# A change to a kernel

A Trainium2 kernel in raw Bass. Each change is traced through the code before it is run; then its result is given, and at the end why.

## The inputs

From the reference program:

~~~python
kernel_name = 'mk_flamingo_gated_d1_seqx_r8_9ce867'
~~~

The reference program's inputs, by name, type and shape:

~~~text
x: float32 [16, 64, 128]
ctx_1024: float32 [16, 64, 128]
mask_BxS2_bf0: bool [16, 64]
g_xattn: float32 [1]
g_ffn: float32 [1]
L0_xattn_Wq: float32 [128, 128]
L0_xattn_bq: float32 [128]
L0_xattn_Wkv: float32 [128, 256]
L0_xattn_bkv: float32 [256]
L0_xattn_Wout: float32 [128, 128]
L0_xattn_bout: float32 [128]
L0_ffn_router_w: float32 [128, 8]
L0_ffn_router_b: float32 [8]
L0_ffn_w_c_fc: float32 [8, 128, 512]
L0_ffn_b_c_fc: float32 [8, 1, 512]
L0_ffn_w_gate: float32 [8, 128, 512]
L0_ffn_b_gate: float32 [8, 1, 512]
L0_ffn_w_c_proj: float32 [8, 512, 128]
L0_ffn_b_c_proj: float32 [8, 1, 128]
~~~

## The kernel

This version passes the check below. Parts that the changes do not touch are left out, as marked.

~~~python
from contextlib import ExitStack
import concourse.bass as bass
from concourse import mybir
F32 = mybir.dt.float32
BF16 = mybir.dt.bfloat16
U8 = mybir.dt.uint8
U32 = mybir.dt.uint32
ALU = mybir.AluOpType
ACT = mybir.ActivationFunctionType
AX_X = mybir.AxisListType.X
EPS = 1e-5
MASKED = -1.0e30
LOAD_FACTOR = 1.2
TOP_K = 2
def gated_attention_moe(nc, x, ctx_in, mask, g_xattn, g_ffn, wq, bq, wkv, bkv, wout, bout,
                        router_w, router_b, w_fc, b_fc, w_gate, b_gate, w_proj, b_proj, out):
    B, T, C = x.shape
    E = router_w.shape[1]
    F = w_fc.shape[2]
    H = 16
    D = C // H
    CAP = int(LOAD_FACTOR * TOP_K * T // E)
    P = 2 * T
    NP = B // 2
    HALF = C // 2
    HH = H // 2
    FC = F // 128
    SLOTS = 2 * CAP
    PS = E * SLOTS
    ES = B * CAP
    GROUPS = [(0, 3), (3, 3), (6, 2)]
    GW = 3 * SLOTS
    SCALE = float(D) ** -0.5
    assert P == 128 and C == 128 and D == 8 and NP == 8 and E == 8
    with ExitStack() as stack:
        def sb(name, shape, dt=F32):
            return stack.enter_context(nc.sbuf_tensor(name, shape, dt))
        def ps(name, shape):
            return stack.enter_context(nc.psum_tensor(name, shape, F32))
        def sem(name):
            return stack.enter_context(nc.semaphore(name))
# ... lines 42 to 60 left out
        rb_bc = sb("rb_bc", [P, E])
        mask_nat = sb("mask_nat", [P, NP, T], U8)
        mask_u8 = sb("mask_u8", [64, NP, T], U8)
        penalty = sb("penalty", [64, NP, T], BF16)
        batch_row = sb("batch_row", [64, P], BF16)
# ... lines 66 to 78 left out
        before = sb("before", [P, P], BF16)
# ... lines 80 to 93 left out
        qbd = sb("qbd", [P, 2, NP, 2, T])
# ... lines 95 to 108 left out
        lg = sb("lg", [P, NP, E])
        mx = sb("mx", [P, NP, 8])
        ix = sb("ix", [P, NP, 8], U32)
# ... lines 112 to 128 left out
        oT = kflat[:, 3 * NP * P:3 * NP * (P + GW)].rearrange("p (g n w) -> p g n w", g=3, n=NP)
        xe = vbd[:, 0:E * NP * SLOTS].rearrange("p (e n s) -> p e n s", e=E, n=NP)
        hs = sb("hs", [128, 2, ES])
        hg = sb("hg", [128, 2, ES])
        z = sb("z", [128, 3, ES])
        osl = sb("osl", [128, 2, 4, C])
        fin = c_sb
        pS = [ps(f"pS{r}", [128, 1024]) for r in range(2)]
        pT2 = ps("pT2", [128, 1024])
        p6 = ps("p6", [128, 512])
        p7 = ps("p7", [128, 512])
        OS_PS = [pT2[:, 512:1024]] * 5 + [pS[0][:, 0:512]]
        LATE = 5
        BANKS = [pS[0][:, 0:512], pS[0][:, 512:1024], pS[1][:, 0:512], pS[1][:, 512:1024]]
        X2T_PS = [p6[:, 2 * P:3 * P]] * LATE + [BANKS[p % 2][:, 0:P] for p in range(LATE, NP)]
        LG_PS = [p7[:, C:C + E]] * LATE + [BANKS[2][:, k * E:(k + 1) * E] for k in range(NP - LATE)]
        O_PS = [p6[:, 0:2 * P]] * (NP - 1) + [BANKS[3][:, 0:2 * P]]
        Y_PS = [p7[:, 0:C]] * (NP - 1) + [BANKS[2][:, 0:C]]
        IDLE = pT2[:, 512:1024]
        COUNT_PS = [pT2[:, 0:512], BANKS[0]]
        XE_PS = [pT2[:, 0:512], BANKS[3], p6[:, :], p7[:, :], BANKS[1], BANKS[2], BANKS[0], BANKS[3]]
        ld_x = [sem(f"ld_x{h}") for h in range(2)]
        ld_ctx = [sem(f"ld_ctx{h}") for h in range(2)]
        ld_wq = sem("ld_wq")
        ld_wkv = sem("ld_wkv")
        ld_bias = sem("ld_bias")
        ld_gate = sem("ld_gate")
        ld_mask = sem("ld_mask")
        ld_wout = sem("ld_wout")
        ld_router = sem("ld_router")
        bT_ps = sem("bT_ps")
        bT_ready = sem("bT_ready")
        ld_exp = [sem(f"ld_exp{e}") for e in range(E)]
        st_out = sem("st_out")
        pool_chain = sem("pool_chain")
        dve_chain = sem("dve_chain")
        c_ident = sem("c_ident")
        c_head = sem("c_head")
# ... lines 167 to 190 left out
        s_ps = sem("s_ps")
        shifted = sem("shifted")
# ... lines 193 to 197 left out
        lg_read = sem("lg_read")
# ... lines 199 to 202 left out
        pT_ps = sem("pT_ps")
# ... lines 204 to 207 left out
        x2_ready = sem("x2_ready")
        xb_ready = sem("xb_ready")
        tg_ready = sem("tg_ready")
        xn2_ready = sem("xn2_ready")
        rstd2_late = sem("rstd2_late")
        xn2_late = sem("xn2_late")
        x2T_ps = sem("x2T_ps")
        x2T_ready = sem("x2T_ready")
        lg_ps = sem("lg_ps")
# ... lines 217 to 239 left out
        XH = NP // 2
        ks_v = ks[:, :].rearrange("p (f g x) -> p f g x", f=2, g=2)
        kbd_v = kbd[:, :, :].rearrange("p h (f g x) -> p h f g x", f=2, g=2)
        def row(v):
            return v.rearrange("(o c) -> o c", o=1)
        def link(eng, chain, count, ins):
            count[0] += 1
            ins.then_inc(chain, 1)
            eng.wait_ge(chain, count[0])
        block = stack.enter_context(nc.Block())
        @block.sync
        def _(sp):
# ... lines 252 to 267 left out
            sp.dma_start(wout_sb[:, :], wout).then_inc(ld_wout, 16)
            sp.dma_start(bout_bc[:, :], row(bout).broadcast_to([P, C])).then_inc(ld_gate, 16)
            sp.dma_start(gx[:, :], row(g_xattn).broadcast_to([P, 1])).then_inc(ld_gate, 16)
            sp.dma_start(gf[:, :], row(g_ffn).broadcast_to([P, 1])).then_inc(ld_gate, 16)
            sp.dma_start(rw_sb[:, :], router_w).then_inc(ld_router, 16)
            sp.dma_start(rb_bc[:, :], row(router_b).broadcast_to([P, E])).then_inc(ld_router, 16)
            for e in range(E):
                sp.dma_start(wfc_sb[:, e, :], w_fc[e]).then_inc(ld_exp[e], 16)
# ... lines 276 to 282 left out
        def _(pool):
            n = [0]
            g = nc.gpsimd
            def then(ins):
                link(pool, pool_chain, n, ins)
            then(g.memset(ident[:, :], 0.0))
# ... lines 289 to 297 left out
            g.memset(mhalf[:, :], -0.5).then_inc(c_head, 1)
            g.memset(vbd[:, 0:B * HH * 16], 0.0).then_inc(c_zero, 1)
            for h in range(2):
                lo, hi = h * XH, (h + 1) * XH
                pool.wait_ge(var_ready, h + 1)
                then(g.tensor_scalar(veps[:, lo:hi], mv[:, lo:hi, 1], EPS, None, ALU.add))
                g.tensor_tensor(rstd[:, lo:hi], veps[:, lo:hi], mhalf[:, lo:hi], ALU.pow).then_inc(rstd_ready, 1)
            g.memset(vbd[:, B * HH * 16:], 0.0).then_inc(c_zero, 1)
            then(g.memset(batch_row[:, :], 0.0))
            g.memset(batch_row[0:1, 0:T], 1.0).then_inc(c_pair, 1)
            pool.wait_ge(c_pair, 1)
            g.memset(batch_row[32:33, T:P], 1.0).then_inc(c_pair, 1)
            pool.wait_ge(c_pair, 2)
            then(g.memset(ones_q[:, :, :], 0.0))
# ... lines 312 to 322 left out
            then(g.memset(before[:, :], 1.0))
            then(g.affine_select(out=before[:, :], in_=before[:, :], compare_op=ALU.is_gt, fill=0.0,
                                 base=0, pattern=[[1, P]], channel_multiplier=-1))
            g.memset(before[0:T, T:P], 0.0).then_inc(c_route, 1)
            pool.wait_ge(c_route, 1)
            then(g.memset(same[:, :], 1.0))
            g.memset(same[0:T, T:P], 0.0).then_inc(c_route, 1)
            pool.wait_ge(c_route, 2)
            g.memset(same[T:P, 0:T], 0.0).then_inc(c_route, 1)
            pool.wait_ge(c_route, 3)
            g.iota(iota_e[:, :], [[1, E]], base=0, channel_multiplier=0,
                   allow_small_or_imprecise_dtypes=True).then_inc(c_route, 1)
            g.iota(iota_s[:, :], [[1, CAP]], base=1, channel_multiplier=0,
                   allow_small_or_imprecise_dtypes=True).then_inc(c_route, 1)
            pool.wait_ge(bias_y_ready, 1)
            pool.wait_ge(tg_ready, 1)
            then(g.tensor_scalar(tb[:, :], bias_y[:, :], tgx[:, 0:1], None, ALU.mult))
            g.tensor_tensor(xb[:, :, :], xt[:, :, :], tb[:, :].unsqueeze(1).broadcast_to([P, NP, C]),
                            ALU.add).then_inc(xb_ready, 1)
            g.memset(disp[:, :, :], 0.0).then_inc(disp_zero, 1)
            g.memset(coll[:, :, :], 0.0).then_inc(disp_zero, 1)
            for p in range(NP):
                pool.wait_ge(x2_stats, p + 1)
                then(g.tensor_scalar(veps2[:, p:p + 1], mv2[:, p, 1:2], EPS, None, ALU.add))
                power = g.tensor_tensor(rstd2[:, p:p + 1], veps2[:, p:p + 1], mhalf[:, p:p + 1], ALU.pow)
                if p < LATE:
                    then(power)
                    g.tensor_scalar(xn2[:, p, :], x2[:, p, :], mv2[:, p, 0:1], rstd2[:, p:p + 1],
                                    ALU.subtract, ALU.mult).then_inc(xn2_ready, 1)
                else:
                    power.then_inc(rstd2_late, 1)
            for a in range(2):
                pool.wait_ge(slot_ready, a + 1)
                q = slice(64 * a, 64 * a + 64)
                cv = coll[q, :, :].rearrange("p n (e a s) -> p (n e) a s", a=2, s=CAP)[:, :, a, :]
                pv = pw[q, :, :].rearrange("p n e -> p (n e)").unsqueeze(2).broadcast_to([T, NP * E, CAP])
                g.tensor_tensor(cv, cv, pv, ALU.mult).then_inc(coll_ready, 1)
                pool.wait_ge(coll_ready, a + 1)
        @block.tensor
        def _(pe):
            mm = nc.tensor.matmul
            def keep_busy(bank, times):
                for _ in range(times):
                    mm(bank[:, 0:128], ident[:, :], ident[:, :], start=True, stop=True)
            pe.wait_ge(c_ident, 1)
            keep_busy(BANKS[1], 7)
            for h in range(2):
                pe.wait_ge(ld_ctx[h], 16)
                for j in range(XH):
                    last = nc.tensor.transpose(pT2[:, 512 * h + 128 * j:512 * h + 128 * j + 128],
                                               c_sb[:, h * XH + j, :], ident[:, :])
                last.then_inc(cT_ps, 1)
                keep_busy(BANKS[1], 2)
            pe.wait_ge(cT_ready, 2)
            pe.wait_ge(ld_wkv, 16)
            cTv = cT[:, :].rearrange("c (n a j) -> c a n j", a=2, j=T)
            for f in range(2):
                for a in range(2):
                    last = mm(BANKS[2 + f][64 * a:64 * a + 64, :], wkv_sb[:, HALF * f:HALF * f + HALF],
                              cTv[:, a], start=True, stop=True, tile_position=(0, 64 * a))
                last.then_inc(k_ps, 1)
            pe.wait_ge(ld_bias, 16 * 6)
            nc.tensor.transpose(BANKS[0][:, 0:77], b_rows[:, :], ident[0:77, 0:77]).then_inc(bT_ps, 1)
            for h in range(2):
                pe.wait_ge(xn_ready, h + 1)
                for j in range(XH):
                    last = nc.tensor.transpose(pT2[:, 512 * h + 128 * j:512 * h + 128 * j + 128],
                                               xn[:, h * XH + j, :], ident[:, :])
                last.then_inc(xT_ps, 1)
            keep_busy(BANKS[1], 2)
            pe.wait_ge(xT_ready, 2)
            pe.wait_ge(ld_wq, 16)
            xTv = xnT[:, :].rearrange("c (n a j) -> c a n j", a=2, j=T)
            for f in range(2):
                for a in range(2):
                    last = mm((p6, p7)[f][64 * a:64 * a + 64, :], wq_sb[:, HALF * f:HALF * f + HALF],
                              xTv[:, a], start=True, stop=True, tile_position=(0, 64 * a))
                last.then_inc(q_ps, 1)
            kv = kbd[:, :, :].rearrange("p h (f n j) -> p f n h j", f=2, n=NP)
            def scores(p):
                if p >= 2:
                    pe.wait_ge(shifted, p - 1)
                if p == NP // 2:
                    pe.wait_ge(qbd_ready_dve, 4)
                    pe.wait_ge(qbd_ready_act, 4)
                    pe.wait_ge(kbd_ready_act, 7)
                    pe.wait_ge(kbd_ready_pool, 4)
                for f in range(2):
                    bank = pS[p % 2][:, 512 * f:512 * f + 512]
                    mm(bank, batch_row[:, :], penalty[:, p, :].unsqueeze(1).broadcast_to([64, HH, T]),
                       start=True, stop=False)
                    last = mm(bank, qbd[:, f, p, :, :].rearrange("p a i -> p (a i)"), kv[:, f, p],
                              start=False, stop=True)
                last.then_inc(s_ps, 1)
            def transpose_probs(p):
                pe.wait_ge(exped, p + 1)
                for h in range(2):
                    if p == 0:
                        pe.wait_ge(v_ready, 8)
                    else:
                        pe.wait_ge(pT_ready, 2 * (p - 1) + h + 1)
                    for m in range(4 * h, 4 * h + 4):
                        last = nc.tensor.transpose(
                            pT2[:, 128 * m:128 * m + 128],
                            pm[:, p % 2, 2 * m:2 * m + 2, :].rearrange("p h j -> p (h j)"), ident[:, :])
                    last.then_inc(pT_ps, 1)
            def weighted_values(p):
                pe.wait_ge(pT_ready, 2 * (p + 1))
# ... lines 431 to 436 left out
                for a in range(2):
                    for q in range(2):
                        for r in range(4):
                            at = (2 * p + a) * 256 + 64 * r + 32 * q
                            m = 2 * r + q
                            last = mm(O_PS[p][32 * r:32 * r + 32, a * T:(a + 1) * T], vbd[:, at:at + 32],
                                      pT[:, p % 2, m * 128 + a * T:m * 128 + (a + 1) * T],
                                      start=(q == 0), stop=(q == 1), tile_position=(0, 32 * r))
                for q in range(2):
                    for r in range(4):
                        m = 2 * r + q
                        last = mm(O_PS[p][32 * r:32 * r + 32, P:2 * P], ones_q[:, q, :],
                                  pT[:, p % 2, m * 128:m * 128 + 128],
                                  start=(q == 0), stop=(q == 1), tile_position=(0, 32 * r))
                last.then_inc(o_ps, 1)
            def turn_x2(p):
                if p < LATE:
                    pe.wait_ge(aT_ready, p + 3)
                    pe.wait_ge(xn2_ready, p + 1)
                else:
                    if p >= LATE + 2:
                        pe.wait_ge(x2T_ready, p - 1)
                    pe.wait_ge(xn2_late, p + 1 - LATE)
                nc.tensor.transpose(X2T_PS[p], xn2[:, p, :], ident[:, :]).then_inc(x2T_ps, 1)
            def logits(p):
                pe.wait_ge(x2T_ready, p + 1)
                if p < LATE:
                    pe.wait_ge(x2_ready, p + 3)
                else:
                    pe.wait_ge(x2_ready, NP)
                if 1 <= p < LATE:
                    pe.wait_ge(lg_read, p)
                mm(LG_PS[p], xn2T[:, p, :], rw_sb[:, :], start=True, stop=True).then_inc(lg_ps, 1)
            def project(p):
                pe.wait_ge(aT_ready, p + 1)
                if 1 <= p < NP - 1:
                    pe.wait_ge(x2_ready, p)
                if 3 <= p < NP - 1:
                    pe.wait_ge(lg_read, p - 2)
                mm(Y_PS[p], aT[:, p % 2, :], wout_sb[:, :], start=True, stop=True).then_inc(y_ps, 1)
            def values(t):
                for b in range(8 * t, 8 * t + 8):
                    for s in range(2):
                        last = mm(pT2[64 * s:64 * s + 64, b * 64:b * 64 + 64],
                                  cT[:, b * T:(b + 1) * T], wv[:, s], start=True, stop=True,
                                  tile_position=(0, 64 * s))
                last.then_inc(v_ps, 1)
            wv = wkv_sb[:, C:2 * C].rearrange("c (m s d) -> c s m d", s=2, d=D)
            values(0)
            pe.wait_ge(c_pair, 2)
            pe.wait_ge(pen_ready, 2)
            pe.wait_ge(bT_ready, 1)
            pe.wait_ge(qbd_ready_dve, 2)
            pe.wait_ge(qbd_ready_act, 2)
            pe.wait_ge(kbd_ready_act, 3)
            pe.wait_ge(kbd_ready_dve, 5)
            scores(0)
            values(1)
            scores(1)
            pe.wait_ge(qbd_ready_act, 4)
            pe.wait_ge(bvm_ready, 1)
            pe.wait_ge(ld_wout, 16)
            mm(p7[:, 0:C], bvm[:, :], wout_sb[:, :], start=True, stop=True).then_inc(bvy_ps, 1)
            pe.wait_ge(c_quarter, 4)
            pe.wait_ge(ld_router, 32)
            for p in range(NP + 1):
                if p >= 6:
                    logits(p - 6)
                if p >= NP - 1:
                    keep_busy(BANKS[1], 2)
                if 1 <= p < NP - 1:
                    scores(p + 1)
                if p >= 1:
                    transpose_probs(p - 1)
                if p >= 3:
                    if p == 3:
                        pe.wait_ge(bias_y_ready, 1)
                    project(p - 3)
                if p >= 5:
                    turn_x2(p - 5)
                if p == NP:
                    keep_busy(BANKS[1], 2)
                if p >= 2:
                    weighted_values(p - 2)
            logits(3)
            weighted_values(NP - 1)
            keep_busy(IDLE, 2)
            project(NP - 2)
            turn_x2(4)
            keep_busy(IDLE, 2)
            project(NP - 1)
            logits(4)
            def counts(g):
                pe.wait_ge(oh_ready, 2 * g + 2)
                pe.wait_ge(c_route, 5)
                first, second = (oh[:, k, g * XH:(g + 1) * XH, :].rearrange("p n e -> p (n e)") for k in range(2))
                w = XH * E
                mm(COUNT_PS[g][:, 0:w], before[:, :], first, start=True, stop=True)
                mm(COUNT_PS[g][:, w:2 * w], before[:, :], second, start=True, stop=False)
                mm(COUNT_PS[g][:, w:2 * w], same[:, :], first, start=False, stop=True).then_inc(pos_ps, 1)
            def dispatch(n):
                pe.wait_ge(disp_ready, (2, 2, 2, 2, 4, 4, 6, 6)[n])
                if n == NP - 1:
                    pe.wait_ge(xe_ready_act, 2)
                mm(XE_PS[n][:, 0:PS], xn2[:, n, :], disp[:, n, :], start=True, stop=True).then_inc(xe_ps, 1)
            turn_x2(5)
            keep_busy(IDLE, 2)
            turn_x2(6)
            counts(0)
            keep_busy(IDLE, 2)
            turn_x2(7)
            keep_busy(IDLE, 2)
            for p in range(LATE, NP):
                logits(p)
            for n in range(XH):
                dispatch(n)
            keep_busy(IDLE, 2)
            counts(1)
            keep_busy(IDLE, 2)
            for n in range(XH, NP):
                dispatch(n)
            keep_busy(IDLE, 3)
            def up(m):
                e, c = divmod(m, FC)
                if m < 2:
                    pe.wait_ge(xe_ready_act, 6)
                    pe.wait_ge(xe_ready_dve, 2)
                else:
                    pe.wait_ge(u_ready, m - 1)
                if c == 0:
                    pe.wait_ge(ld_exp[e], 48)
                rhs = xe[:, e, :, :].rearrange("c n s -> c (n s)")
                mm(pS[m % 2][:, 0:ES], wfc_sb[:, e, 128 * c:128 * c + 128], rhs, start=True, stop=True)
                mm(pS[m % 2][:, 512:512 + ES], wg_sb[:, e, 128 * c:128 * c + 128], rhs,
                   start=True, stop=True).then_inc(hg_ps, 1)
            def down(m):
                e, c = divmod(m, FC)
                pe.wait_ge(z_ready, m + 1)
                if c == 0 and e >= 1:
                    pe.wait_ge(oT_ready, e)
                last = mm(pT2[:, 0:ES], wp_sb[:, e, c, :], z[:, m % 3, :], start=(c == 0), stop=(c == FC - 1))
                if c == FC - 1:
                    last.then_inc(f_ps, 1)
            def turn_coll(i):
                gr, h = divmod(i, 2)
                e0, ne = GROUPS[gr]
                w = ne * SLOTS
                if i >= 1:
                    pe.wait_ge(collT_ready, i)
                for j in range(4):
                    last = nc.tensor.transpose(pT2[0:w, 512 + 128 * j:512 + 128 * j + 128],
                                               coll[:, 4 * h + j, e0 * SLOTS:e0 * SLOTS + w], ident[:, :])
                last.then_inc(cT2_ps, 1)
            def turn_out(i):
                gr, h = divmod(i, 2)
                e0, ne = GROUPS[gr]
                w = ne * SLOTS
                pe.wait_ge(collT_ready, 6)
                if 1 <= i < 5:
                    pe.wait_ge(os_ready, i)
                pe.wait_ge(oT_ready, e0 + ne)
                for j in range(4):
                    last = nc.tensor.transpose(OS_PS[i][0:w, 128 * j:128 * j + 128],
                                               oT[:, gr, 4 * h + j, 0:w], ident[:, :])
                last.then_inc(os_ps, 1)
            def collect(i):
                gr, h = divmod(i, 2)
                w = GROUPS[gr][1] * SLOTS
                pe.wait_ge(os_ready, i + 1)
                for j in range(4):
                    last = mm((p6, p7)[h][:, 128 * j:128 * j + 128], collT[0:w, gr, 4 * h + j, :],
                              osl[0:w, i % 2, j, :], start=(gr == 0 and j == 0), stop=(gr == 2),
                              skip_group_check=True)
                last.then_inc(yf_ps, 1)
            M = E * FC
            extra = {10: lambda: (pe.wait_ge(coll_ready, 2), turn_coll(0)), 11: lambda: turn_coll(1),
# ... lines 613 to 629 left out
        def _(act):
# ... lines 631 to 641 left out
            act.wait_ge(bT_ps, 1)
            sc.activation(bT[:, :], BANKS[0][:, 0:77], ACT.Copy).then_inc(bT_ready, 1)
            act.wait_ge(bT_ready, 1)
            act.wait_ge(k_ps, 1)
            sc.activation(ks[:, 0:512], BANKS[2], ACT.Identity, bias=bk_sb[:, 0:1]).then_inc(k_ready, 1)
            act.wait_ge(xT_ps, 2)
            sc.activation(xnT[:, 512:1024], pT2[:, 512:1024], ACT.Copy).then_inc(xT_ready, 1)
# ... lines 649 to 672 left out
            def later_keys(h):
                sc.activation(kbd_v[:, h, :, 1, :], ks_v[:, :, 1, :], ACT.Copy, scale=hmask[:, h:h + 1]
                              ).then_inc(kbd_ready_act, 1)
# ... lines 676 to 678 left out
            def exps(p):
                act.wait_ge(shifted, p + 1)
                sc.activation(pm[:, p % 2, :, :], pm[:, p % 2, :, :], ACT.Exp).then_inc(exped, 1)
            def x2T_out(p):
                act.wait_ge(x2T_ps, p + 1)
                sc.activation(xn2T[:, p, :], X2T_PS[p], ACT.Copy).then_inc(x2T_ready, 1)
            def probs_out(p):
                if p >= 2:
                    act.wait_ge(o_ps, p - 1)
                for h in range(2):
                    act.wait_ge(pT_ps, 2 * p + h + 1)
                    sc.activation(pT[:, p % 2, 512 * h:512 * h + 512], pT2[:, 512 * h:512 * h + 512],
                                  ACT.Copy).then_inc(pT_ready, 1)
# ... lines 692 to 701 left out
            def slots_in(n):
                act.wait_ge(xe_ps, n + 1)
                sc.activation(xe[:, :, n, :], XE_PS[n][:, 0:PS].rearrange("c (e s) -> c e s", e=E),
                              ACT.Copy).then_inc(xe_ready_act, 1)
# ... lines 706 to 713 left out
            def hidden(m):
                e, c = divmod(m, FC)
                act.wait_ge(hg_ps, m + 1)
                if m >= 2:
                    act.wait_ge(u_ready, m - 1)
                sc.activation(hs[:, m % 2, :], pS[m % 2][:, 0:ES], ACT.Identity,
                              bias=bfc_sb[:, e, c:c + 1]).then_inc(h_ready, 1)
            def silu(m):
                act.wait_ge(u_ready, m + 1)
                sc.activation(z[:, m % 3, :], hg[:, m % 2, :], ACT.Silu).then_inc(z_ready, 1)
            def expert_out(e):
                gr = min(e // 3, 2)
                k = e - GROUPS[gr][0]
                act.wait_ge(f_ps, e + 1)
                sc.activation(oT[:, gr, :, k * SLOTS:(k + 1) * SLOTS],
                              pT2[:, 0:ES].rearrange("c (n s) -> c n s", n=NP), ACT.Identity,
                              bias=bp_sb[:, e:e + 1]).then_inc(oT_ready, 1)
            M = E * FC
# ... lines 732 to 739 left out
        def _(dve):
            v = nc.vector
            n = [0]
            def then(ins):
                link(dve, dve_chain, n, ins)
            def norm_stats(src, st, m_v, k):
                then(v.bn_stats(st[:, k, :], src[:, k, :]))
                return v.bn_aggr(m_v[:, k, :], st[:, k, :])
            v.memset(penalty[:, :, :], 0.0).then_inc(dve_chain, 1)
            n[0] += 1
            v.memset(qbd[:, :, :, :, :], 0.0).then_inc(qbd_zero, 1)
            for h in range(2):
                dve.wait_ge(ld_x[h], 16)
                for k in range(h * XH, (h + 1) * XH):
                    v.bn_stats(stats[:, k, :], x_sb[:, k, :]).then_inc(dve_chain, 1)
                n[0] += XH
                dve.wait_ge(dve_chain, n[0])
                for k in range(h * XH, (h + 1) * XH):
                    last = v.bn_aggr(mv[:, k, :], stats[:, k, :])
                    if k < (h + 1) * XH - 1:
                        last.then_inc(dve_chain, 1)
                        n[0] += 1
                last.then_inc(var_ready, 1)
            for h in range(2):
                dve.wait_ge(rstd_ready, h + 1)
                for k in range(h * XH, (h + 1) * XH):
                    last = v.tensor_scalar(xn[:, k, :], x_sb[:, k, :], mv[:, k, 0:1], rstd[:, k:k + 1],
                                           ALU.subtract, ALU.mult)
                last.then_inc(xn_ready, 1)
            dve.wait_ge(bT_ready, 1)
            v.tensor_scalar(bqs[:, :], bq_sb, SCALE, None, ALU.mult).then_inc(bqs_ready, 1)
            dve.wait_ge(k_ps, 2)
            v.tensor_scalar(ks[:, 512:1024], BANKS[3], bk_sb[:, 1:2], None, ALU.add).then_inc(k_ready, 1)
            dve.wait_ge(xT_ps, 1)
            v.tensor_copy(xnT[:, 0:512], pT2[:, 0:512]).then_inc(xT_ready, 1)
# ... lines 775 to 785 left out
            for h in range(2):
                for a in range(2):
                    q = slice(64 * a, 64 * a + 64)
                    v.tensor_scalar(qbd[q, 0, h * XH:h * XH + XH, a, :],
                                    p6[q, 256 * h:256 * h + 256].rearrange("p (n i) -> p n i", n=XH),
                                    bq_sb[q, 0:1], SCALE, ALU.add, ALU.mult).then_inc(qbd_ready_dve, 1)
            v.tensor_copy(bvm[:, :], bv_sb.broadcast_to([C, P])).then_inc(bvm_ready, 1)
            then(v.tensor_reduce(nmask[:, :], mask_nat[:, :, :], AX_X, ALU.add))
            then(v.tensor_scalar(live[:, :], nmask[:, :], -1.0, float(T), ALU.mult, ALU.add))
            then(v.reciprocal(rlive[:, :], live[:, :]))
            then(v.tensor_tensor(nmask[:, :], live[:, :], rlive[:, :], ALU.mult))
            v.tensor_tensor(nanfix[:, :], nmask[:, :], nmask[:, :], ALU.subtract).then_inc(nan_ready, 1)
            def shift(p):
                dve.wait_ge(s_ps, p + 1)
                sv = pS[p % 2][:, :].rearrange("p (h j) -> p h j", h=H)
                then(v.tensor_reduce(negmax[:, p, :], sv, AX_X, ALU.max, negate=True))
                if p >= 2:
                    dve.wait_ge(pT_ps, 2 * (p - 1))
                v.tensor_tensor(pm[:, p % 2, :, :], sv, negmax[:, p, :].unsqueeze(2).broadcast_to([P, H, T]),
                                ALU.add).then_inc(shifted, 1)
            def attention_out(p):
                dve.wait_ge(o_ps, p + 1)
                then(v.reciprocal(rden[:, p % 2, :], O_PS[p][:, P:2 * P]))
                if p >= 2:
                    dve.wait_ge(y_ps, p - 1)
                v.tensor_tensor(aT[:, p % 2, :], O_PS[p][:, 0:P], rden[:, p % 2, :], ALU.mult).then_inc(aT_ready, 1)
            def normalise_late(p):
                dve.wait_ge(rstd2_late, p + 1 - LATE)
                v.tensor_scalar(xn2[:, p, :], x2[:, p, :], mv2[:, p, 0:1], rstd2[:, p:p + 1],
                                ALU.subtract, ALU.mult).then_inc(xn2_late, 1)
            def best(p):
                if p == 0:
                    dve.wait_ge(ld_router, 32)
                dve.wait_ge(lg_ps, p + 1)
                v.tensor_tensor(lg[:, p, :], LG_PS[p], rb_bc[:, :], ALU.add).then_inc(lg_read, 1)
                dve.wait_ge(lg_read, p + 1)
                then(v.max(mx[:, p, :], lg[:, p, :]))
                v.max_index(ix[:, p, :], mx[:, p, :], lg[:, p, :]).then_inc(dve_chain, 1)
                n[0] += 1
            def residual(p):
                if p == 0:
                    dve.wait_ge(xb_ready, 1)
                    dve.wait_ge(tg_ready, 2)
                dve.wait_ge(y_ps, p + 1)
                v.scalar_tensor_tensor(out=x2[:, p, :], in0=Y_PS[p], scalar=tgx[:, 0:1], in1=xb[:, p, :],
                                       op0=ALU.mult, op1=ALU.add).then_inc(x2_ready, 1)
                dve.wait_ge(x2_ready, p + 1)
                norm_stats(x2, stats2, mv2, p).then_inc(x2_stats, 1)
            for p in range(NP + 1):
                if p >= 6:
                    best(p - 6)
                if p < NP:
                    shift(p)
                if p == 1:
                    dve.wait_ge(bvy_ps, 1)
                    dve.wait_ge(ld_gate, 48)
                    v.tensor_tensor(bias_y[:, :], p7[:, 0:C], bout_bc[:, :], ALU.add).then_inc(bias_y_ready, 1)
                if p >= 3:
                    residual(p - 3)
                if p >= 2:
                    attention_out(p - 2)
            def best_late():
                pairs = slice(LATE, NP)
                dve.wait_ge(lg_ps, NP)
                v.tensor_tensor(lg[:, pairs, :], BANKS[2][:, 0:(NP - LATE) * E].rearrange("p (n e) -> p n e", e=E),
                                rb_bc[:, :].unsqueeze(1).broadcast_to([P, NP - LATE, E]), ALU.add
                                ).then_inc(lg_read, 1)
                dve.wait_ge(lg_read, LATE + 1)
                for p in range(LATE, NP):
                    v.max(mx[:, p, :], lg[:, p, :]).then_inc(dve_chain, 1)
                n[0] += NP - LATE
                dve.wait_ge(dve_chain, n[0])
                for p in range(LATE, NP):
                    v.max_index(ix[:, p, :], mx[:, p, :], lg[:, p, :]).then_inc(dve_chain, 1)
                n[0] += NP - LATE
            def choices(g):
                pairs = slice(g * XH, (g + 1) * XH)
                dve.wait_ge(dve_chain, n[0])
                dve.wait_ge(c_route, 5)
                then(v.tensor_copy(idf[:, :, pairs].rearrange("p k n -> p n k"), ix[:, pairs, 0:2]))
                for k in range(2):
                    v.tensor_tensor(oh[:, k, pairs, :], iota_e[:, :].unsqueeze(1).broadcast_to([P, XH, E]),
                                    idf[:, k, pairs].unsqueeze(2).broadcast_to([P, XH, E]), ALU.is_equal
                                    ).then_inc(oh_ready, 1)
            def places(g):
                pairs = slice(g * XH, (g + 1) * XH)
                w = XH * E
                dve.wait_ge(pos_ps, g + 1)
                dve.wait_ge(oh_ready, 2 * g + 2)
                for k, pos in ((0, pos0), (1, pos1)):
                    v.scalar_tensor_tensor(out=pos[:, pairs, :].rearrange("p n e -> p (n e)"),
                                           in0=COUNT_PS[g][:, k * w:(k + 1) * w], scalar=1.0,
                                           in1=oh[:, k, pairs, :].rearrange("p n e -> p (n e)"),
                                           op0=ALU.add, op1=ALU.mult).then_inc(dve_chain, 1)
                n[0] += 2
                dve.wait_ge(dve_chain, n[0])
                then(v.tensor_tensor(slot[:, pairs, :], pos0[:, pairs, :], pos1[:, pairs, :], ALU.add))
            def dispatching(lo, hi, a):
                q = slice(64 * a, 64 * a + 64)
                dvw = disp[q, lo:hi, :].rearrange("p n (e a s) -> p (n e) a s", a=2, s=CAP)
                v.tensor_tensor(dvw[:, :, a, :],
                                slot[q, lo:hi, :].rearrange("p n e -> p (n e)").unsqueeze(2)
                                .broadcast_to([T, (hi - lo) * E, CAP]),
                                iota_s[q, :].unsqueeze(1).broadcast_to([T, (hi - lo) * E, CAP]), ALU.is_equal
                                ).then_inc(disp_ready, 1)
            best(3)
            attention_out(NP - 1)
            residual(NP - 2)
            choices(0)
            residual(NP - 1)
            normalise_late(5)
            normalise_late(6)
            places(0)
            best(4)
            dve.wait_ge(disp_zero, 2)
            dispatching(0, XH, 0)
            normalise_late(7)
            dispatching(0, XH, 1)
            best_late()
            choices(1)
            v.tensor_tensor(dl[:, :], mx[:, :, 1], mx[:, :, 0], ALU.subtract).then_inc(dl_ready, 1)
            places(1)
            for lo in (XH, XH + 2):
                for a in range(2):
                    dispatching(lo, lo + 2, a)
            for i in (5, 7):
                dve.wait_ge(xe_ps, i + 1)
                v.tensor_copy(xe[:, :, i, :], XE_PS[i][:, 0:PS].rearrange("c (e s) -> c e s", e=E)
                              ).then_inc(xe_ready_dve, 1)
            def gate(m):
                e, c = divmod(m, FC)
                dve.wait_ge(h_ready, m + 1)
                if m >= 2:
                    dve.wait_ge(z_ready, m - 1)
                v.scalar_tensor_tensor(out=hg[:, m % 2, :], in0=pS[m % 2][:, 512:512 + ES],
                                       scalar=bg_sb[:, e, c:c + 1], in1=hs[:, m % 2, :],
                                       op0=ALU.add, op1=ALU.mult).then_inc(u_ready, 1)
            def coll_out(i):
                gr, h = divmod(i, 2)
                w = GROUPS[gr][1] * SLOTS
                dve.wait_ge(cT2_ps, i + 1)
                v.tensor_copy(collT[0:w, gr, 4 * h:4 * h + 4, :].rearrange("s n t -> s (n t)"),
                              pT2[0:w, 512:1024]).then_inc(collT_ready, 1)
            def slots_out(i):
                gr, h = divmod(i, 2)
                w = GROUPS[gr][1] * SLOTS
                dve.wait_ge(os_ps, i + 1)
                if i >= 2:
                    dve.wait_ge(yf_ps, i - 1)
                v.tensor_copy(osl[0:w, i % 2, :, :].rearrange("s n c -> s (n c)"),
                              OS_PS[i][0:w, :]).then_inc(os_ready, 1)
            def weights():
# ... lines 938 to 941 left out
                for k, w in ((0, pw0), (1, pw1)):
                    v.tensor_tensor(w[:, :, :], oh[:, k, :, :],
                                    pr[:, k, :].unsqueeze(2).broadcast_to([P, NP, E]), ALU.mult
                                    ).then_inc(dve_chain, 1)
                v.tensor_scalar(slotc[:, :, :], slot[:, :, :], float(CAP), None, ALU.min).then_inc(dve_chain, 1)
                n[0] += 3
                dve.wait_ge(dve_chain, n[0])
                then(v.tensor_tensor(pw[:, :, :], pw0[:, :, :], pw1[:, :, :], ALU.add))
            def reads_of(a):
                q = slice(64 * a, 64 * a + 64)
                cv = coll[q, :, :].rearrange("p n (e a s) -> p (n e) a s", a=2, s=CAP)[:, :, a, :]
                v.tensor_tensor(cv, slotc[q, :, :].rearrange("p n e -> p (n e)").unsqueeze(2)
                                .broadcast_to([T, NP * E, CAP]),
                                iota_s[q, :].unsqueeze(1).broadcast_to([T, NP * E, CAP]), ALU.is_equal
                                ).then_inc(slot_ready, 1)
            M = E * FC
# ... lines 958 to 970 left out
            for h in range(2):
                dve.wait_ge(yf_ps, 5 + h)
                v.scalar_tensor_tensor(out=fin[:, 4 * h:4 * h + 4, :].rearrange("p n c -> p (n c)"),
                                       in0=(p6, p7)[h][:, :], scalar=tgf[:, 0:1],
                                       in1=x2[:, 4 * h:4 * h + 4, :].rearrange("p n c -> p (n c)"),
                                       op0=ALU.mult, op1=ALU.add).then_inc(fin_ready, 1)
_INS = ["x", "ctx_1024", "mask_BxS2_bf0", "g_xattn", "g_ffn", "L0_xattn_Wq", "L0_xattn_bq", "L0_xattn_Wkv",
        "L0_xattn_bkv", "L0_xattn_Wout", "L0_xattn_bout", "L0_ffn_router_w", "L0_ffn_router_b",
        "L0_ffn_w_c_fc", "L0_ffn_b_c_fc", "L0_ffn_w_gate", "L0_ffn_b_gate", "L0_ffn_w_c_proj",
        "L0_ffn_b_c_proj"]
_OUTS = [((16, 64, 128), "float32")]
def kernel(**inputs):
# ... lines 983 to 988 left out
    for name in _INS:
        a = _np.ascontiguousarray(inputs[name])
        arrays[f"in_{name}_dram"] = a
        args.append(nc.dram_tensor(f"in_{name}_dram", a.shape, _mybir.dt.from_np(a.dtype), kind="ExternalInput").ap())
    for i, (shape, dtype) in enumerate(_OUTS):
        dt = _mybir.dt.from_np(_np.dtype(dtype))
        args.append(nc.dram_tensor(f"out_{i}_dram", shape, dt, kind="ExternalOutput").ap())
# ... lines 996 to 1000 left out
~~~

## The check

Each version is built for the chip and then run in the instruction-level simulator with its race detector on. The run must end, and the outputs must be finite and agree with the reference within bounds. A version can fail by a data race, a semaphore race, a deadlock, NaN or inf, wrong values, a read of memory that it has not written, or a refusal by the build. The simulator fills memory that was never written with NaN and refuses most reads of bytes that still belong to an earlier tile.

## Change 1, to the kernel above

~~~diff
--- before.py
+++ after.py
@@ -138,10 +138,12 @@
         p6 = ps("p6", [128, 512])
         p7 = ps("p7", [128, 512])
         OS_PS = [pT2[:, 512:1024]] * 5 + [pS[0][:, 0:512]]
-        LATE = 5
+        LATE = 4
+        DVE_NORM = 5
         BANKS = [pS[0][:, 0:512], pS[0][:, 512:1024], pS[1][:, 0:512], pS[1][:, 512:1024]]
         X2T_PS = [p6[:, 2 * P:3 * P]] * LATE + [BANKS[p % 2][:, 0:P] for p in range(LATE, NP)]
-        LG_PS = [p7[:, C:C + E]] * LATE + [BANKS[2][:, k * E:(k + 1) * E] for k in range(NP - LATE)]
+        LG_PS = [(p7[:, C + p * E:C + (p + 1) * E] if p < LATE else BANKS[2][:, (p - LATE) * E:(p - LATE + 1) * E])
+                 for p in range(NP)]
         O_PS = [p6[:, 0:2 * P]] * (NP - 1) + [BANKS[3][:, 0:2 * P]]
         Y_PS = [p7[:, 0:C]] * (NP - 1) + [BANKS[2][:, 0:C]]
         IDLE = pT2[:, 512:1024]
@@ -345,7 +347,7 @@
                 pool.wait_ge(x2_stats, p + 1)
                 then(g.tensor_scalar(veps2[:, p:p + 1], mv2[:, p, 1:2], EPS, None, ALU.add))
                 power = g.tensor_tensor(rstd2[:, p:p + 1], veps2[:, p:p + 1], mhalf[:, p:p + 1], ALU.pow)
-                if p < LATE:
+                if p < DVE_NORM:
                     then(power)
                     g.tensor_scalar(xn2[:, p, :], x2[:, p, :], mv2[:, p, 0:1], rstd2[:, p:p + 1],
                                     ALU.subtract, ALU.mult).then_inc(xn2_ready, 1)
@@ -399,21 +401,21 @@
                               xTv[:, a], start=True, stop=True, tile_position=(0, 64 * a))
                 last.then_inc(q_ps, 1)
             kv = kbd[:, :, :].rearrange("p h (f n j) -> p f n h j", f=2, n=NP)
-            def scores(p):
-                if p >= 2:
+            def scores(p, f):
+                if p >= 2 and f == 0:
                     pe.wait_ge(shifted, p - 1)
-                if p == NP // 2:
+                if p == NP // 2 and f == 0:
                     pe.wait_ge(qbd_ready_dve, 4)
                     pe.wait_ge(qbd_ready_act, 4)
                     pe.wait_ge(kbd_ready_act, 7)
                     pe.wait_ge(kbd_ready_pool, 4)
-                for f in range(2):
-                    bank = pS[p % 2][:, 512 * f:512 * f + 512]
-                    mm(bank, batch_row[:, :], penalty[:, p, :].unsqueeze(1).broadcast_to([64, HH, T]),
-                       start=True, stop=False)
-                    last = mm(bank, qbd[:, f, p, :, :].rearrange("p a i -> p (a i)"), kv[:, f, p],
-                              start=False, stop=True)
-                last.then_inc(s_ps, 1)
+                bank = pS[p % 2][:, 512 * f:512 * f + 512]
+                mm(bank, batch_row[:, :], penalty[:, p, :].unsqueeze(1).broadcast_to([64, HH, T]),
+                   start=True, stop=False)
+                last = mm(bank, qbd[:, f, p, :, :].rearrange("p a i -> p (a i)"), kv[:, f, p],
+                          start=False, stop=True)
+                if f == 1:
+                    last.then_inc(s_ps, 1)
             def transpose_probs(p):
                 pe.wait_ge(exped, p + 1)
                 for h in range(2):
@@ -456,23 +458,21 @@
                 else:
                     if p >= LATE + 2:
                         pe.wait_ge(x2T_ready, p - 1)
-                    pe.wait_ge(xn2_late, p + 1 - LATE)
+                    if p < DVE_NORM:
+                        pe.wait_ge(xn2_ready, p + 1)
+                    else:
+                        pe.wait_ge(xn2_late, p + 1 - DVE_NORM)
                 nc.tensor.transpose(X2T_PS[p], xn2[:, p, :], ident[:, :]).then_inc(x2T_ps, 1)
             def logits(p):
                 pe.wait_ge(x2T_ready, p + 1)
-                if p < LATE:
-                    pe.wait_ge(x2_ready, p + 3)
-                else:
-                    pe.wait_ge(x2_ready, NP)
-                if 1 <= p < LATE:
-                    pe.wait_ge(lg_read, p)
+                pe.wait_ge(x2_ready, p + 3 if p < LATE else NP)
                 mm(LG_PS[p], xn2T[:, p, :], rw_sb[:, :], start=True, stop=True).then_inc(lg_ps, 1)
             def project(p):
                 pe.wait_ge(aT_ready, p + 1)
                 if 1 <= p < NP - 1:
                     pe.wait_ge(x2_ready, p)
-                if 3 <= p < NP - 1:
-                    pe.wait_ge(lg_read, p - 2)
+                if p == NP - 2:
+                    pe.wait_ge(lg_read, 1)
                 mm(Y_PS[p], aT[:, p % 2, :], wout_sb[:, :], start=True, stop=True).then_inc(y_ps, 1)
             def values(t):
                 for b in range(8 * t, 8 * t + 8):
@@ -490,9 +490,11 @@
             pe.wait_ge(qbd_ready_act, 2)
             pe.wait_ge(kbd_ready_act, 3)
             pe.wait_ge(kbd_ready_dve, 5)
-            scores(0)
+            scores(0, 0)
+            scores(0, 1)
             values(1)
-            scores(1)
+            scores(1, 0)
+            scores(1, 1)
             pe.wait_ge(qbd_ready_act, 4)
             pe.wait_ge(bvm_ready, 1)
             pe.wait_ge(ld_wout, 16)
@@ -500,14 +502,16 @@
             pe.wait_ge(c_quarter, 4)
             pe.wait_ge(ld_router, 32)
             for p in range(NP + 1):
-                if p >= 6:
-                    logits(p - 6)
                 if p >= NP - 1:
                     keep_busy(BANKS[1], 2)
                 if 1 <= p < NP - 1:
-                    scores(p + 1)
+                    scores(p + 1, 0)
                 if p >= 1:
                     transpose_probs(p - 1)
+                if 1 <= p < NP - 1:
+                    scores(p + 1, 1)
+                if p >= 6:
+                    logits(p - 6)
                 if p >= 3:
                     if p == 3:
                         pe.wait_ge(bias_y_ready, 1)
@@ -525,7 +529,6 @@
             turn_x2(4)
             keep_busy(IDLE, 2)
             project(NP - 1)
-            logits(4)
             def counts(g):
                 pe.wait_ge(oh_ready, 2 * g + 2)
                 pe.wait_ge(c_route, 5)
@@ -540,22 +543,22 @@
                     pe.wait_ge(xe_ready_act, 2)
                 mm(XE_PS[n][:, 0:PS], xn2[:, n, :], disp[:, n, :], start=True, stop=True).then_inc(xe_ps, 1)
             turn_x2(5)
-            keep_busy(IDLE, 2)
+            counts(0)
+            keep_busy(IDLE, 4)
             turn_x2(6)
-            counts(0)
             keep_busy(IDLE, 2)
             turn_x2(7)
             keep_busy(IDLE, 2)
             for p in range(LATE, NP):
                 logits(p)
-            for n in range(XH):
+            for n in range(XH - 1):
                 dispatch(n)
-            keep_busy(IDLE, 2)
             counts(1)
-            keep_busy(IDLE, 2)
+            dispatch(XH - 1)
+            keep_busy(IDLE, 1)
             for n in range(XH, NP):
                 dispatch(n)
-            keep_busy(IDLE, 3)
+            keep_busy(IDLE, 1)
             def up(m):
                 e, c = divmod(m, FC)
                 if m < 2:
@@ -810,18 +813,25 @@
                     dve.wait_ge(y_ps, p - 1)
                 v.tensor_tensor(aT[:, p % 2, :], O_PS[p][:, 0:P], rden[:, p % 2, :], ALU.mult).then_inc(aT_ready, 1)
             def normalise_late(p):
-                dve.wait_ge(rstd2_late, p + 1 - LATE)
+                dve.wait_ge(rstd2_late, p + 1 - DVE_NORM)
                 v.tensor_scalar(xn2[:, p, :], x2[:, p, :], mv2[:, p, 0:1], rstd2[:, p:p + 1],
                                 ALU.subtract, ALU.mult).then_inc(xn2_late, 1)
-            def best(p):
-                if p == 0:
-                    dve.wait_ge(ld_router, 32)
-                dve.wait_ge(lg_ps, p + 1)
-                v.tensor_tensor(lg[:, p, :], LG_PS[p], rb_bc[:, :], ALU.add).then_inc(lg_read, 1)
-                dve.wait_ge(lg_read, p + 1)
-                then(v.max(mx[:, p, :], lg[:, p, :]))
-                v.max_index(ix[:, p, :], mx[:, p, :], lg[:, p, :]).then_inc(dve_chain, 1)
-                n[0] += 1
+            def best(g):
+                pairs = range(g * XH, (g + 1) * XH)
+                both = slice(g * XH, (g + 1) * XH)
+                dve.wait_ge(ld_router, 32)
+                dve.wait_ge(lg_ps, (g + 1) * XH)
+                src = p7[:, C:C + XH * E] if g == 0 else BANKS[2][:, 0:XH * E]
+                v.tensor_tensor(lg[:, both, :], src.rearrange("p (n e) -> p n e", e=E),
+                                rb_bc[:, :].unsqueeze(1).broadcast_to([P, XH, E]), ALU.add).then_inc(lg_read, 1)
+                dve.wait_ge(lg_read, g + 1)
+                for p in pairs:
+                    v.max(mx[:, p, :], lg[:, p, :]).then_inc(dve_chain, 1)
+                n[0] += XH
+                dve.wait_ge(dve_chain, n[0])
+                for p in pairs:
+                    v.max_index(ix[:, p, :], mx[:, p, :], lg[:, p, :]).then_inc(dve_chain, 1)
+                n[0] += XH
             def residual(p):
                 if p == 0:
                     dve.wait_ge(xb_ready, 1)
@@ -832,8 +842,6 @@
                 dve.wait_ge(x2_ready, p + 1)
                 norm_stats(x2, stats2, mv2, p).then_inc(x2_stats, 1)
             for p in range(NP + 1):
-                if p >= 6:
-                    best(p - 6)
                 if p < NP:
                     shift(p)
                 if p == 1:
@@ -842,22 +850,10 @@
                     v.tensor_tensor(bias_y[:, :], p7[:, 0:C], bout_bc[:, :], ALU.add).then_inc(bias_y_ready, 1)
                 if p >= 3:
                     residual(p - 3)
+                if p == NP:
+                    normalise_late(DVE_NORM)
                 if p >= 2:
                     attention_out(p - 2)
-            def best_late():
-                pairs = slice(LATE, NP)
-                dve.wait_ge(lg_ps, NP)
-                v.tensor_tensor(lg[:, pairs, :], BANKS[2][:, 0:(NP - LATE) * E].rearrange("p (n e) -> p n e", e=E),
-                                rb_bc[:, :].unsqueeze(1).broadcast_to([P, NP - LATE, E]), ALU.add
-                                ).then_inc(lg_read, 1)
-                dve.wait_ge(lg_read, LATE + 1)
-                for p in range(LATE, NP):
-                    v.max(mx[:, p, :], lg[:, p, :]).then_inc(dve_chain, 1)
-                n[0] += NP - LATE
-                dve.wait_ge(dve_chain, n[0])
-                for p in range(LATE, NP):
-                    v.max_index(ix[:, p, :], mx[:, p, :], lg[:, p, :]).then_inc(dve_chain, 1)
-                n[0] += NP - LATE
             def choices(g):
                 pairs = slice(g * XH, (g + 1) * XH)
                 dve.wait_ge(dve_chain, n[0])
@@ -888,20 +884,18 @@
                                 .broadcast_to([T, (hi - lo) * E, CAP]),
                                 iota_s[q, :].unsqueeze(1).broadcast_to([T, (hi - lo) * E, CAP]), ALU.is_equal
                                 ).then_inc(disp_ready, 1)
-            best(3)
+            best(0)
             attention_out(NP - 1)
             residual(NP - 2)
             choices(0)
             residual(NP - 1)
-            normalise_late(5)
             normalise_late(6)
             places(0)
-            best(4)
+            normalise_late(7)
             dve.wait_ge(disp_zero, 2)
             dispatching(0, XH, 0)
-            normalise_late(7)
             dispatching(0, XH, 1)
-            best_late()
+            best(1)
             choices(1)
             v.tensor_tensor(dl[:, :], mx[:, :, 1], mx[:, :, 0], ALU.subtract).then_inc(dl_ready, 1)
             places(1)
~~~

### Trace

1. The diff, in order:
   - `LATE` 5→4 and new `DVE_NORM = 5`. `X2T_PS[4]` moves from p6 to `BANKS[0]`. `LG_PS` becomes p7 columns 128..159 (p<4) and `BANKS[2]` columns 0..31 (p≥4).
   - Pool: the branch uses `DVE_NORM`.
   - PE: `scores` is split by half. `turn_x2`, `logits` and `project` change waits. `logits` moves behind the second half in the loop. `logits(4)`, `counts` and some `keep_busy` calls move.
   - DVE: `best` is batched over four pairs and leaves the loop, `normalise_late(5)` enters it, and the tail is reordered.

2. Normalisation counts. Pool handles p=0..4 with `xn2_ready` (five increments) and p=5..7 with `rstd2_late` (three). `normalise_late(5)` waits for 1, (6) for 2, (7) for 3, and they issue in that order. `turn_x2(4)` waits `xn2_ready` 5; `turn_x2(5..7)` wait `xn2_late` 1..3. The constants agree. In trip p=8 DVE runs `residual(5)` first, giving `x2_stats` 6, which lets Pool make rstd2[5]; no cycle.

3. Split scores. At PE trip p=1, `scores(2, 0)` waits `shifted` 1 and writes pS[0] 0:512; `transpose_probs(0)` writes pT2; `scores(2, 1)` writes pS[0] 512:1024 and raises `s_ps` to 3. Could PE wait on its own second half? `transpose_probs(p-1)` needs `exped` p, hence shift(p-1), whose scores came a trip earlier. It also needs copies from `probs_out(p-2)`, which need transposes already issued. At p=6, `scores(7, 1)` follows `transpose_probs(5)`, needing shift(5) only. The ACT loop that orders these copies is left out; the printed dependencies form no cycle. Each half opens and closes its own group in its own bank.

4. p7 shared by logits and projections. At p=6, `logits(0)` waits `x2_ready` 3, so the reads of Y 0..2 are over; `project(3)` also waits 3. At p=8, `logits(2)` waits 5 and follows project(4). `logits(3)` waits 6 and follows project(5). With columns 128+8p, does a later `start=True` destroy an earlier logit? The Trainium skill's PSUM page states that the flag clears bits, not data, and nothing accumulates there afterwards. DVE reads p7[:,128:160] after `lg_ps` 4, and `project(6)` waits `lg_read` 1, so the bank has no concurrent writer. Dropping the per-pair `lg_read` waits is therefore covered: no logit is read before all four exist.

5. Order around `best(0)`. It needs logits(3), which precedes `project(6)` on PE and needs only residual(5). DVE reaches `best(0)` before `attention_out(7)`; PE reaches wv(7) without `lg_read`. `residual(6)` then gets `y_ps` 7, `choices(0)` raises `oh_ready` to 2, and counts(0), now before turn_x2(6), can run. Beforehand turn_x2(5) needs only `xn2_late` 1, already produced in the loop. No deadlock.

6. Late transposes. `turn_x2(4)` writes `BANKS[0]`, last read by shift(6); its `xn2_ready` 5 implies residual(4), which follows shift(7). turn_x2(6) reuses the bank after `x2T_ready` 5, so ACT has read pair 4. turn_x2(7) waits 6 before reusing `BANKS[1]`. The dropped `aT_ready` wait belonged to p6, which pair 4 no longer uses.

7. Second batch. `logits(4..7)` wait `x2_ready` 8, after residual(7) read Y from `BANKS[2]`. `best(1)` waits `lg_ps` 8 and `lg_read` 2; the add and its broadcast have shape [128,4,8]. Max and index operations are separated by the `dve_chain` wait, and `choices` waits n[0].

8. Dispatch. dispatch(0..2) use pT2 0:512, `BANKS[3]` and p6 after `disp_ready` 2. counts(1) overwrites `BANKS[0]`; logits(6) already waited `x2T_ready` 7. dispatch(3) uses p7 after best(0) and residual(6). choices(1) does not need slots_in(3), so moving it behind counts(1) cannot lock. dispatch(5) needs `disp_ready` 4, after best(1) read `BANKS[2]`; dispatch(6) needs 6, after places(1) read `BANKS[0]`.

9. The `keep_busy(BANKS[1], 2)` at p=7. It writes pS[0] 512:640, in the bank shift(6) reads. Formerly logits(1) came ahead of it with `x2_ready` 4, and residual(3) follows shift(6) on DVE. Now logits(1) comes after. What else had PE waited for? At p=6: `shifted` 6, `exped` 6, `x2T_ready` 1, `x2_ready` 3, `aT_ready` 4, `xn2_ready` 2, `pT_ready` 10. None of these printed waits reaches shift(6).

10. The rest of that path is `weighted_values(4)`, whose opening lines are left out. It writes p6 straight after turn_x2(1) put X2T_PS[1] in p6 for ACT, so the passing kernel needs an order against `x2T_out(1)` there, namely `x2T_ready` 2. `x2T_out(1)` shares ACT's queue with exps(6), which waits `shifted` 7. If exps(6) comes first, the wait covers shift(6). The ACT loop is left out too, so this is open, not shown. At p=8 the same call is safe, since transpose_probs(6) waited `exped` 7.

11. Weighing. Counts, banks and cycles close on printed lines. The riskiest new access is the p=7 `keep_busy` into `BANKS[1]`; the printed lines alone leave it unordered with shift(6), while the necessary p6 hand-over through ACT probably orders it. A pass is forecast, with a bank race between PE and DVE as the main alternative.

Verdict before the run: it passes the check (chance of passing: 66 in 100).

### Result

The version failed with a data race.

~~~text
PsumBankConflict: PSUM bank conflict (core 0): PE WRITE(pS0) and the earlier DVE READ(pS0) both use PSUM bank 1, partitions 0-31, and nothing orders them: the earlier instruction is DVE instruction #78 and engine PE is only synchronized with DVE instructions through #76.
Prior Instruction I-1499 : DVE TensorTensor wait:S[pT_ps]>=10 out=[dt.float32@pm_set:[[2048, 128], [1, 1024]]] in=[dt.float32@pS0_set:[[1024, 128], [1, 1024]], dt.float32@negmax_set+96:[[128, 128], [1, 16], [0, 64]]] op=AluOpType.add  update:S[shifted]++1
Current Instruction I-576 :  PE Matmult out=[dt.float32@pS0_set+512:[[1024, 128], [1, 128]]] in=[dt.float32@ident_set:[[128, 128], [1, 128]], dt.float32@ident_set:[[128, 128], [1, 128]]] start_tensor_calc=True stop_tensor_calc=True tile_size=(128, 128) tile_position=(0, 0) 
~~~

## Trying a fix

Step 9 found it. The message's PE write, `pS0_set+512`, is the p=7 `keep_busy`; DVE #78, waiting `pT_ps` 10, is shift(6)'s add. Moving `logits(1)` behind the call removed its `x2_ready` 4. A direct `shifted` 7 wait supplies the order without undoing that move.

~~~diff
--- before.py
+++ after.py
@@ -504,4 +504,5 @@
             for p in range(NP + 1):
                 if p >= NP - 1:
+                    pe.wait_ge(shifted, NP - 1)
                     keep_busy(BANKS[1], 2)
                 if 1 <= p < NP - 1:
~~~

The seventh `shifted` increment is raised by DVE #78 itself, so both `keep_busy` calls at p=7 and p=8 follow its read. shift(6) needs only `s_ps` 7 and `pT_ps` 10, both issued by trip p=5, so no cycle arises. An eighth increment follows the counted ones on DVE. Left-out ACT and PE lines may still hide a conflict after the change of `LATE`; a pass is likely. Chance of passing: 84 in 100.

The patched version passed the check.

The run confirms that the added wait closes the reported pair and that no second fault shows in the simulator; the patched version was not run on a chip. The patch cures the fault: shift(6) must finish before the p=7 dummy products, so their overlap with its read is given up. `transpose_probs(6)` needed `exped` 7 anyway. At p=8 the wait is already met.

## Why change 1 failed

Two engines that touch one PSUM bank and quadrant need an order, by the message and the Trainium skill's PSUM page. Before the change, `residual(3)` supplied it: it follows `shift(6)` in DVE's queue and raises the count that `logits(1)` awaited. On a chip (not run) an overlap raises `PSUM_COLLISION` and spoils the read; the dummy product can also overwrite unread scores.

The trace in hindsight. Step 9 found the exact pair, and its recount holds: `shifted` 6, `exped` 6, `x2_ready` 3 and `aT_ready` 4 all stop short of `shift(6)`.

Step 11 went wrong. Step 10 named a possible path, an `x2T_ready` 2 wait with `exps(6)` ahead of `x2T_out(1)` on ACT, and rightly left it open; step 11 then said that it "probably orders it" and forecast a pass. Neither was printed, and the message shows that no such path reached the read. Step 11 also says that banks close on printed lines, which its own next sentence denies for `BANKS[1]`.

Step 3 has a smaller slip that does not bear on the race: the scores that `shift(p-1)` reads are issued two trips before `transpose_probs(p-1)`, or ahead of the loop, not one trip before it.

The printed code pointed to the race. `scores(7, 0)` asks for `shifted` 6, because it writes the other pair of banks, and step 9 itself named the lost wait. That finding should have decided the forecast. The p=8 call is safe as step 10 says, through `exped` 7. The patched version passed with the one added wait.

To carry over. When a block holding a wait is moved later in an engine's queue, list every access that now comes before it, dummy matmuls included. For each, find what still orders it against conflicting accesses of other engines, be it a direct wait or a chain of waits and queue order; in PSUM, accesses to one bank and quadrant conflict. Do not let a supposed wait outweigh a missing printed one.
